# A change to a kernel

A Trainium2 kernel in raw Bass. Each change is traced through the code before it is run; then its result is given, and at the end why.

## The kernel

This version passes the check below. Parts that the changes do not touch are left out, as marked.

~~~python
from contextlib import ExitStack
import concourse.bass as bass
from concourse import mybir
P = 128
# ... lines 5 to 10 stand in the diff
RMAX = bass.bass_isa.ReduceOp.max
MAGIC = 12582912.0
BIG = 3.0e38
HEADS, TOP_K_RATIO = 4, 0.3
LN_EPS, RMS_EPS, Q_EPS = 1e-5, 1e-6, 1e-5
def build(nc, x, ctx_h, Wq, Wk, gamma_raw, w_gate, w_up, w_down, out):
    B, N, D = x.shape
    DM = ctx_h.shape[2]
    F = w_gate.shape[0]
    NT = N // P
    KD = D // P
    NU = F // 512
    KF = F // P
    TILES = B * NT
    GROUP = 2048
    K_TOP = max(1, int(N * TOP_K_RATIO))
    SIM_SCALE = 1.0 / (float(DM // HEADS) ** 0.5 * HEADS)
# ... lines 28 to 33 stand in the diff
        def sb(name, shape, dt=F32):
            return stack.enter_context(nc.sbuf_tensor(name, shape, dt))
        def ps(name, shape, dt=F32):
            return stack.enter_context(nc.psum_tensor(name, shape, dt))
        def sem(name):
            return stack.enter_context(nc.semaphore(name))
        X = sb("X", [P, B, NT, D])
        C = sb("C", [P, B, NT, DM])
        WgT = sb("WgT", [P, F // P, KD, P], BF16)
        WuT = sb("WuT", [P, F // P, KD, P], BF16)
        WdT = sb("WdT", [P, KF, D], BF16)
        identf = sb("identf", [P, P])
        onesf = sb("onesf", [P, P])
        wqk = sb("wqk", [P, 2, DM])
        M = sb("M", [P, DM])
        iota8 = sb("iota8", [P, 8])
        halfc = sb("halfc", [P, 8])
        gam = sb("gam", [P, 8])
        wsum = sb("wsum", [P, 3, 4])
        wm = sb("wm", [P, 3])
        ws = sb("ws", [P, 3])
        S0 = sb("S0", [P, 4 * GROUP])
        S1 = sb("S1", [P, 4 * GROUP])
        wq_b = sb("wq_b", [P, 2, GROUP], BF16)
# ... lines 58 to 74 stand in the diff
        mvx = sb("mvx", [P, NT, 2])
# ... lines 76 to 92 stand in the diff
        hsc = sb("hsc", [P, 8])
        qh = sb("qh", [P, 4])
        dh = sb("dh", [P, 4])
        G = [ps(f"G{k}", [P, 512]) for k in range(2)]
        U = [ps(f"U{k}", [P, 512]) for k in range(2)]
        DN = ps("DN", [P, 512])
# ... lines 99 to 104 stand in the diff
        s_xin = [sem(f"s_xin{k}") for k in range(B)]
        s_win = [[sem(f"s_win{w}_{g}") for g in range(4)] for w in range(3)]
        s_const = sem("s_const")
# ... lines 108 to 114 stand in the diff
        s_msb = sem("s_msb")
# ... lines 116 to 118 left out
        hT_ready = sem("hT_ready")
        gt_psum = sem("gt_psum")
        GT_ready = sem("GT_ready")
        sim_psum = sem("sim_psum")
        sim_ready = sem("sim_ready")
# ... lines 124 to 131 stand in the diff
        miss_ready = sem("miss_ready")
# ... lines 133 to 136 left out
        x1_ready = sem("x1_ready")
# ... lines 138 to 143 stand in the diff
        xqT_ready = [sem(f"xqT_ready{k}") for k in range(NT)]
        g_psum = sem("g_psum")
        u_psum = sem("u_psum")
        silu_done = sem("silu_done")
        mul_done = sem("mul_done")
        ssh_ready = sem("ssh_ready")
        amh_ready = sem("amh_ready")
        hcoef = sem("hcoef")
# ... lines 152 to 155 left out
        final_done = sem("final_done")
# ... lines 157 to 162 stand in the diff
            sp.dma_start(wqk[:, 0, :], Wq).then_inc(s_small, 16)
            sp.dma_start(wqk[:, 1, :], Wk).then_inc(s_small, 16)
            sp.dma_start(gam[:, 0:1], gamma_raw.to_broadcast([P, 1])).then_inc(s_small, 16)
            sp.dma_start(X[:, 0], x[0].rearrange("(t p) d -> p t d", p=P)).then_inc(s_xin[0], 16)
            for w, src in ((0, w_gate), (1, w_up)):
                for g in range(4):
                    sp.dma_start(STAGE[w][:, g * GROUP:(g + 1) * GROUP].rearrange("p (c d) -> p c d", d=D),
                                 src[g * 512:(g + 1) * 512, :].rearrange("(c p) d -> p c d", p=P)
# ... lines 171 to 191 stand in the diff
                    if a:
                        sp.wait_ge(u_psum, NU * (NT * (a - 1) + j + 1))
                    sp.dma_start_transpose(xqT[:, j], qx[:, j, :]).then_inc(xqT_ready[j], 16)
            def store(i):
# ... lines 196 to 202 stand in the diff
                sp.wait_ge(hq_ready, i + 1)
# ... lines 204 to 208 left out
            store(TILES - 2)
            store(TILES - 1)
            sp.wait_ge(s_out, 16 * TILES)
        @block.tensor
        def _(pe):
            def pre(a):
                if a:
                    pe.wait_ge(sim_ready, NT * a)
                for j in range(NT):
                    last = nc.tensor.transpose(AT[:, j * P:(j + 1) * P], C[:, a, j, :], identf[:, :])
# ... lines 219 to 253 stand in the diff
                u = NU * i + n
                if n == 0:
                    pe.wait_ge(xqT_ready[t], 16 * (b + 1))
                if u >= 2:
                    pe.wait_ge(silu_done, u - 1)
                for k in range(KD):
                    last = nc.tensor.matmul(G[u % 2][:, :], xqT[:, t, k, :], WgT[:, 4 * n:4 * n + 4, k, :],
                                            start=(k == 0), stop=(k == KD - 1))
                last.then_inc(g_psum, 1)
                if u >= 2:
                    pe.wait_ge(mul_done, u - 1)
# ... lines 265 to 267 left out
                last.then_inc(u_psum, 1)
            def down(i):
# ... lines 270 to 272 left out
                for k in range(KF):
                    last = nc.tensor.matmul(DN[:, :], hqT[:, i % 2, k, :], WdT[:, k, :],
                                            start=(k == 0), stop=(k == KF - 1))
                last.then_inc(down_psum, 1)
            pe.wait_ge(s_small, 48)
            pe.wait_ge(s_const, 5)
            nc.tensor.matmul(TR[:, 0:DM], wqk[:, 0, :], wqk[:, 1, :], start=True, stop=True).then_inc(s_m, 1)
            pe.wait_ge(s_ctx, 16)
# ... lines 281 to 307 stand in the diff
        def _(act):
# ... lines 309 to 364 stand in the diff
                act.wait_ge(g_psum, u + 1)
                if n == 0:
                    act.wait_ge(xcoef, b + 1)
                if u >= 2:
                    act.wait_ge(mul_done, u - 1)
                A(sg[:, u % 2, :], G[u % 2][:, :], ACT.Silu, scale=gsc[:, b % 2, t:t + 1]).then_inc(silu_done, 1)
            def squares(i, half):
                act.wait_ge(mul_done, NU * i + 2 * half + 2)
                if i >= 4 and half == 0:
                    act.wait_ge(hcoef, i - 3)
                A(junk_a[:, 2 * (i % 2) + half, :], h[:, i % 2, half * 1024:(half + 1) * 1024], ACT.Square,
                  accum_out=ssh[:, i % 4, half:half + 1]).then_inc(ssh_ready, 1)
            def scale_h(i):
                act.wait_ge(hcoef, i + 1)
                if i:
# ... lines 380 to 397 stand in the diff
            A(M[:, :], TR[:, 0:DM], ACT.Copy, scale=SIM_SCALE).then_inc(s_msb, 1)
            evac_hT(0)
            evac_GT(0)
# ... lines 401 to 423 stand in the diff
                        squares(i - 1, 1)
                    if n == 2:
# ... lines 426 to 433 stand in the diff
        def _(dve):
            V = nc.vector
            def sim_stats(a, js):
                for j in js:
                    dve.wait_ge(sim_ready, NT * a + j + 1)
                    V.bn_stats(bns[:, j, :], sim[:, j, :])
                dve.drain()
                for j in js:
                    last = V.bn_aggr(mvs[:, j, :], bns[:, j, :])
                last.then_inc(simstat, 1)
            def x_stats(a, js):
                if js[0] == 0:
                    dve.wait_ge(s_xin[a], 16)
                for j in js:
                    V.bn_stats(bnx[:, j, :], X[:, a, j, :])
                dve.drain()
# ... lines 450 to 472 stand in the diff
                V.tensor_reduce(miss[:, 0:1], idx, AX.X, ALU.max, apply_absolute_value=True)
                dve.drain()
                V.tensor_scalar(miss[:, 1:2], miss[:, 0:1], 4.0, None, ALU.is_gt).then_inc(miss_ready, 1)
            def threshold(a):
                V.tensor_scalar(idx, c_fin, -1.0, float(K_TOP - 1), ALU.mult, ALU.add)
                dve.drain()
                V.tensor_scalar(idx, idx, 0.0, 7.0, ALU.max, ALU.min)
# ... lines 480 to 486 left out
            def masked(a):
                for j in range(NT):
                    dve.wait_ge(sig_ready, NT * a + j + 1)
                    V.scalar_tensor_tensor(sig[:, j, :], sim[:, j, :], thr[:, j:j + 1], sig[:, j, :],
                                           ALU.is_ge, ALU.mult).then_inc(a_ready, 1)
            def x1(a):
# ... lines 493 to 534 stand in the diff
                lo, hi, mid, c, up, dl, dr = (brk[:, k:k + 1] for k in range(7))
                with dve.If(missed != 0):
                    for j in range(NT):
                        V.tensor_reduce(lo, sim[:, j, :], AX.X, ALU.min)
                        V.tensor_reduce(hi, sim[:, j, :], AX.X, ALU.max)
                        V.tensor_reduce(dl, sim[:, j, :], AX.X, ALU.max, apply_absolute_value=True)
# ... lines 541 to 545 left out
                        with dve.Fori(0, BISECTIONS):
                            V.tensor_scalar(dl, lo, 0.5, None, ALU.mult)
                            dve.drain()
                            V.scalar_tensor_tensor(mid, hi, 0.5, dl, ALU.mult, ALU.add)
                            dve.drain()
                            V.tensor_scalar(mask[:, :], sim[:, j, :], mid, None, ALU.is_ge, ALU.add, accum_out=c)
                            dve.drain()
                            V.tensor_scalar(up, c, float(K_TOP), None, ALU.is_ge)
                            V.tensor_scalar(dr, c, float(K_TOP), None, ALU.is_lt)
                            dve.drain()
# ... lines 556 to 562 stand in the diff
                dve.wait_ge(silu_done, u + 1)
# ... lines 564 to 577 stand in the diff
                dve.wait_ge(down_psum, i + 1)
                dve.wait_ge(hcoef, i + 1)
                V.scalar_tensor_tensor(X[:, b, t, :], DN[:, :], dh[:, i % 4:i % 4 + 1], X[:, b, t, :],
                                       ALU.mult, ALU.add).then_inc(final_done, 1)
            def w_scale(w):
                dve.wait_ge(s_wtot, w + 1)
                V.tensor_reduce(wm[:, w:w + 1], DN[:, 0:4], AX.X, ALU.add)
                dve.drain()
# ... lines 586 to 595 stand in the diff
                                    ALU.add, ALU.min)
                    dve.drain()
# ... lines 598 to 626 stand in the diff
        def _(pool):
            G_ = nc.gpsimd
            rsq, root, recip = halfc[:, 0:1], halfc[:, 1:2], halfc[:, 2:3]
            def bc(col, n):
                return col.to_broadcast([P, n])
            G_.memset(identf[:, :], 0.0)
# ... lines 633 to 644 left out
            def sigmoids(a, js):
                for j in js:
                    pool.wait_ge(sim_ready, NT * a + j + 1)
                    G_.tensor_scalar(sig[:, j, :], sig[:, j, :], gam[:, 2:3], gam[:, 2:3],
                                     ALU.mult, ALU.add).then_inc(sig_ready, 1)
            def first_threshold(a):
                pool.wait_ge(simstat, 2 * a + 2)
# ... lines 652 to 670 stand in the diff
                    G_.tensor_scalar(thr_t, nthr, -1.0, 0.0, ALU.mult, ALU.add).then_inc(thr_dve, 1)
            def ln_coef(a):
                pool.wait_ge(xstat, 2 * a + 2)
                G_.tensor_scalar(lnc[:, 3, :], mvx[:, :, 1], LN_EPS, 1.0, ALU.add, ALU.mult)
                pool.drain()
                G_.tensor_tensor(lnc[:, 0, :], lnc[:, 3, :], bc(rsq, NT), ALU.pow)
                pool.drain()
                G_.tensor_scalar(lnc[:, 3, :], lnc[:, 0, :], gam[:, 3:4], 0.0, ALU.mult, ALU.add)
                pool.drain()
# ... lines 680 to 689 stand in the diff
                for j in range(NT):
# ... lines 691 to 809 stand in the diff
# ... lines 810 to 828 left out
~~~

## The check

Each version is built for the chip and then run in the instruction-level simulator with its race detector on. The run must end, and the outputs must be finite and agree with the reference within bounds. A version can fail by a data race, a semaphore race, a deadlock, NaN or inf, wrong values, a read of memory that it has not written, or a refusal by the build. The simulator fills memory that was never written with NaN and refuses most reads of bytes that still belong to an earlier tile.

## Change 1, to the kernel above

~~~diff
--- before.py
+++ after.py
@@ -5,6 +5,7 @@
 F32 = mybir.dt.float32
 BF16 = mybir.dt.bfloat16
 I32 = mybir.dt.int32
+I8 = mybir.dt.int8
 ALU = mybir.AluOpType
 ACT = mybir.ActivationFunctionType
 AX = mybir.AxisListType
@@ -28,6 +29,7 @@
     AIM = K_TOP - 4.5
     START_Z = 0.525
     STEPS = (1 / 170, 1 / 250, 1 / 250, 1 / 500)
+    LEAD = 4
     BISECTIONS = 300
     assert NT == 4 and DM == P and NU == 4 and N == D == 512
     with ExitStack() as stack:
@@ -58,17 +60,19 @@
         S0b = S0[:, :].bitcast(BF16)
         hq = S0b[:, 0:2 * F].rearrange("p (a f) -> p a f", a=2)
         hqT = S0b[:, 2 * F:4 * F].rearrange("p (a k m) -> p a k m", a=2, k=KF)
-        sg = S0[:, 2 * F:2 * F + 1024].rearrange("p (a f) -> p a f", a=2)
-        junk_a = S0b[:, 4 * F + 2048:6 * F + 2048].rearrange("p (a f) -> p a f", a=4)
+        junk_w = WdT[:, :, :].rearrange("p k d -> p (k d)").rearrange("p (g f) -> p g f", g=4)
         h = S1[:, 0:2 * F].rearrange("p (a f) -> p a f", a=2)
         yh = S1[:, 2 * F:3 * F]
-        hT = sb("hT", [P, 2, N])
-        GT = sb("GT", [P, 2, N])
+        sg = S1[:, 3 * F:3 * F + 1024].rearrange("p (a f) -> p a f", a=2)
+        junk_a = S1[:, 3 * F + 1024:4 * F].bitcast(I8).rearrange("p (a f) -> p a f", a=4)
+        hT = sb("hT", [P, N])
+        GT = sb("GT", [P, N])
         sim = sb("sim", [P, NT, N])
+        xc = sb("xc", [P, NT, N])
         sig = sb("sig", [P, NT, N])
         mask = sb("mask", [P, N])
         below = sb("below", [P, N])
-        junk_s = sb("junk_s", [P, NT, N], BF16)
+        junk_s = sb("junk_s", [P, NT, N], I8)
         qx = sb("qx", [P, NT, D], BF16)
         xqT = sb("xqT", [P, NT, KD, P], BF16)
         bnx = sb("bnx", [P, NT, 6])
@@ -76,17 +80,18 @@
         bns = sb("bns", [P, NT, 6])
         mvs = sb("mvs", [P, NT, 2])
         lnc = sb("lnc", [P, 4, NT])
-        srch = sb("srch", [P, 12, NT])
-        sd, nthr, thr_t, sdg2, sdg3, cs, cnt, step_t, c_fin, idx, thr, ptmp = (srch[:, k, :] for k in range(12))
+        srch = sb("srch", [P, 8, NT])
+        sd, nthr, thr_t, cs, c_fin, idx, thr, ptmp = (srch[:, k, :] for k in range(8))
         m8 = sb("m8", [P, NT, 8])
         pick = sb("pick", [P, NT, 8])
         miss = sb("miss", [P, 2])
         flag = sb("flag", [P, 2])
         brk = sb("brk", [P, 8])
         xs = sb("xs", [P, 12, NT])
-        sumx, nmean, ssx, amx, rs, rr, inv_x, t0_x, t1_x, qsx, xs_u1, xs_u2 = (xs[:, k, :] for k in range(12))
+        sumx, nmean, ssx, amx, var_x, rr, m_x, dx, inv_x, qsx, su_x = (xs[:, k, :] for k in range(11))
         gsc = sb("gsc", [P, 2, NT])
         usc = sb("usc", [P, 2, NT])
+        su2 = sb("su2", [P, 2, NT])
         ssh = sb("ssh", [P, 4, 2])
         am4 = sb("am4", [P, 4, NU])
         amh = sb("amh", [P, 4])
@@ -99,6 +104,7 @@
         AT = ps("AT", [P, 512])
         SIM = ps("SIM", [P, 512])
         TR = ps("TR", [P, 512])
+        TRB = [TR, SIM]
         SB = [SIM, AT]
         s_small = sem("s_small")
         s_ctx = sem("s_ctx")
@@ -108,7 +114,9 @@
         s_wabs = sem("s_wabs")
         s_wtot = sem("s_wtot")
         s_wscale = sem("s_wscale")
-        s_wy = sem("s_wy")
+        s_wy_act = sem("s_wy_act")
+        s_wy_pool = sem("s_wy_pool")
+        dve_step = sem("dve_step")
         s_wq = sem("s_wq")
         s_wtg = [sem(f"s_wtg{k}") for k in range(2)]
         s_m = sem("s_m")
@@ -124,8 +132,6 @@
         sig_ready = sem("sig_ready")
         xstat = sem("xstat")
         simstat = sem("simstat")
-        lncoef = sem("lncoef")
-        lnx_ready = sem("lnx_ready")
         thr_act = sem("thr_act")
         thr_dve = sem("thr_dve")
         cnt_act = sem("cnt_act")
@@ -138,6 +144,8 @@
         xc_ready = sem("xc_ready")
         ssx_ready = sem("ssx_ready")
         amx_ready = sem("amx_ready")
+        rr_ready = sem("rr_ready")
+        qsx_ready = sem("qsx_ready")
         xcoef = sem("xcoef")
         yx_ready = sem("yx_ready")
         qx_ready = sem("qx_ready")
@@ -157,6 +165,11 @@
         s_out = sem("s_out")
         STAGE = [S0, S1, S0]
         block = stack.enter_context(nc.Block())
+        def attention_slot(attn, slot):
+            for a in range(1, B):
+                k = slot + LEAD - NU * NT * (a - 1)
+                if LEAD <= k < NU * NT + LEAD or (a > 1 and 0 <= k < LEAD):
+                    attn(a, k)
         @block.sync
         def _(sp):
             sp.dma_start(C[:, :, :, :], ctx_h.rearrange("b (t p) d -> p b t d", p=P)).then_inc(s_ctx, 16)
@@ -171,21 +184,20 @@
                                  ).then_inc(s_win[w][g], 16)
             for k in range(1, B):
                 sp.dma_start(X[:, k], x[k].rearrange("(t p) d -> p t d", p=P)).then_inc(s_xin[k], 16)
-            n = 0
-            for w, dst in ((0, WgT), (1, WuT), (2, None)):
+            def w_transposes(w, dst):
                 for g in range(4):
+                    n = 4 * w + g
                     sp.wait_ge(s_wq, n + 1)
                     if n >= 1:
                         sp.wait_ge(s_wtg[(n - 1) % 2], 16 * ((n - 1) // 2 + 1))
                     if w < 2:
                         o = dst[:, 4 * g:4 * g + 4].rearrange("p c k m -> p (c k) m")
                     else:
-                        o = WdT[:, :, g * P:(g + 1) * P]
+                        o = dst[:, :, g * P:(g + 1) * P]
                     sp.dma_start_transpose(o, wq_b[:, n % 2, :]).then_inc(s_wtg[n % 2], 16)
                     if w == 0:
                         sp.dma_start(S0[:, g * GROUP:(g + 1) * GROUP],
                                      w_down[g * P:(g + 1) * P, :]).then_inc(s_win[2][g], 16)
-                    n += 1
             def xq(a):
                 for j in range(NT):
                     sp.wait_ge(qx_ready, NT * a + j + 1)
@@ -196,7 +208,10 @@
                 sp.wait_ge(final_done, i + 1)
                 b, t = divmod(i, NT)
                 sp.dma_start(out[b, t * P:(t + 1) * P, :], X[:, b, t, :]).then_inc(s_out, 16)
+            w_transposes(0, WgT)
+            w_transposes(1, WuT)
             xq(0)
+            w_transposes(2, WdT)
             for i in range(TILES):
                 if i % NT == NT - 1 and i + 1 < TILES:
                     xq(i // NT + 1)
@@ -219,35 +234,36 @@
                 last.then_inc(ctxT_psum, 1)
             def pre_g(a):
                 pe.wait_ge(hT_ready, a + 1)
-                nc.tensor.matmul(AT[:, :], M[:, :], hT[:, a % 2, :], start=True, stop=True).then_inc(gt_psum, 1)
+                nc.tensor.matmul(AT[:, :], M[:, :], hT[:, :], start=True, stop=True).then_inc(gt_psum, 1)
             def sims(a, js):
                 for j in js:
                     if j == js[0]:
                         pe.wait_ge(GT_ready, a + 1)
                     if j >= 2:
                         pe.wait_ge(sim_ready, NT * a + j - 1)
-                    elif a:
-                        pe.wait_ge(sim_ready, NT * a)
-                    nc.tensor.matmul(SB[j % 2][:, :], GT[:, a % 2, j * P:(j + 1) * P], hT[:, a % 2, :],
+                    elif a and j == 0:
+                        pe.wait_ge(x1_ready, NT * a)
+                    nc.tensor.matmul(SB[j % 2][:, :], GT[:, j * P:(j + 1) * P], hT[:, :],
                                      start=True, stop=True).then_inc(sim_psum, 1)
             def a_transposes(a):
                 pe.wait_ge(a_ready, NT * a + NT)
                 for j in range(NT):
-                    if NT * a + j:
-                        pe.wait_ge(x1_ready, NT * a + j)
+                    if NT * a + j >= 2:
+                        pe.wait_ge(x1_ready, NT * a + j - 1)
                     for s in range(NT):
-                        last = nc.tensor.transpose(TR[:, s * P:(s + 1) * P], sig[:, s, j * P:(j + 1) * P], identf[:, :])
+                        last = nc.tensor.transpose(TRB[j % 2][:, s * P:(s + 1) * P], sig[:, s, j * P:(j + 1) * P],
+                                                   identf[:, :])
                     last.then_inc(aT_psum, 1)
-            def attn(a, s):
-                if s == 0:
+            def attn(a, k):
+                if k == 0:
                     sims(a, (0, 1))
-                if s == 1:
+                elif k == 1:
                     sims(a, (2, 3))
-                if s == 8 and a + 1 < B:
+                elif k == 8 and a + 1 < B:
                     pre(a + 1)
-                if s == 9 and a + 1 < B:
+                elif k == 10 and a + 1 < B:
                     pre_g(a + 1)
-                if s == 14:
+                elif k == 15:
                     a_transposes(a)
             def gate_up(i, n):
                 b, t = divmod(i, NT)
@@ -281,27 +297,32 @@
             pre(0)
             pe.wait_ge(s_msb, 1)
             pre_g(0)
-            sims(0, (0, 1))
-            sims(0, (2, 3))
-            for w in range(3):
-                if w == 2:
-                    for s in range(2, 14):
-                        attn(0, s)
+            attn(0, 0)
+            attn(0, 1)
+            def w_total(w):
                 pe.wait_ge(s_wabs, 4 * (w + 1))
                 if w:
                     pe.wait_ge(s_wscale, w)
                 nc.tensor.matmul(DN[:, 0:4], onesf[:, :], wsum[:, w, :], start=True, stop=True).then_inc(s_wtot, 1)
-            attn(0, 14)
-            pe.wait_ge(s_wtg[0], 16 * 6)
-            pe.wait_ge(s_wtg[1], 16 * 6)
+            w_total(0)
+            w_total(1)
+            attn(0, 8)
+            attn(0, 10)
+            attn(0, 15)
+            attn(1, 0)
+            attn(1, 1)
+            w_total(2)
+            pe.wait_ge(s_wtg[0], 16 * 4)
+            pe.wait_ge(s_wtg[1], 16 * 4)
             for i in range(TILES):
-                b, t = divmod(i, NT)
                 for n in range(NU):
                     gate_up(i, n)
                     if n == 1 and i >= 2:
+                        if i == 2:
+                            pe.wait_ge(s_wtg[0], 16 * 6)
+                            pe.wait_ge(s_wtg[1], 16 * 6)
                         down(i - 2)
-                    if b + 1 < B:
-                        attn(b + 1, NU * t + n)
+                    attention_slot(attn, NU * i + n)
             down(TILES - 2)
             down(TILES - 1)
         @block.scalar
@@ -309,56 +330,38 @@
             A = nc.scalar.activation
             def evac_hT(a):
                 act.wait_ge(ctxT_psum, a + 1)
-                A(hT[:, a % 2, :], AT[:, :], ACT.Copy).then_inc(hT_ready, 1)
+                A(hT[:, :], AT[:, :], ACT.Copy).then_inc(hT_ready, 1)
             def evac_GT(a):
                 act.wait_ge(gt_psum, a + 1)
-                A(GT[:, a % 2, :], AT[:, :], ACT.Copy).then_inc(GT_ready, 1)
+                A(GT[:, :], AT[:, :], ACT.Copy).then_inc(GT_ready, 1)
             def sims(a, js):
                 for j in js:
                     act.wait_ge(sim_psum, NT * a + j + 1)
-                    if a:
-                        act.wait_ge(qx_ready, NT * (a - 1) + j + 1)
+                    if a and j == 0:
                         act.wait_ge(aT_psum, NT * a)
                         act.wait_ge(w_ready, NT * a)
                     A(sim[:, j, :], SB[j % 2][:, :], ACT.Copy)
                     A(sig[:, j, :], SB[j % 2][:, :], ACT.Tanh, scale=0.5).then_inc(sim_ready, 1)
-            def counts(a, r, js):
-                for j in js:
-                    if j == js[0]:
-                        act.wait_ge(thr_act, 2 * a + r + 1)
+            def counts(a, r):
+                act.wait_ge(thr_act, 4 * a + r + 1)
+                for j in range(NT):
                     A(junk_s[:, j, :], sim[:, j, :], ACT.Sign, bias=nthr[:, j:j + 1],
                       accum_out=cs[:, j:j + 1]).then_inc(cnt_act, 1)
-            def lnx(a, js):
-                act.wait_ge(lncoef, a + 1)
-                for j in js:
-                    A(X[:, a, j, :], X[:, a, j, :], ACT.Identity, bias=lnc[:, 2, j:j + 1],
-                      scale=lnc[:, 1, j:j + 1]).then_inc(lnx_ready, 1)
             def x_squares(a):
                 for j in range(NT):
                     act.wait_ge(xc_ready, NT * a + j + 1)
-                    A(junk_s[:, j, :], sim[:, j, :], ACT.Square, accum_out=ssx[:, j:j + 1]).then_inc(ssx_ready, 1)
-            def x_scale(a):
-                act.wait_ge(xcoef, a + 1)
-                act.wait_ge(amx_ready, NT * a + NT)
-                for j in range(NT):
-                    A(sim[:, j, :], sim[:, j, :], ACT.Identity, bias=halfc[:, 3:4],
-                      scale=qsx[:, j:j + 1]).then_inc(yx_ready, 1)
-            def attn(a, s):
-                if s < 2:
-                    sims(a, (2 * s, 2 * s + 1))
-                elif s in (3, 4):
-                    counts(a, 0, (2 * (s - 3), 2 * (s - 3) + 1))
-                elif s in (5, 6):
-                    counts(a, 1, (2 * (s - 5), 2 * (s - 5) + 1))
-                elif s in (7, 8):
-                    lnx(a, (2 * (s - 7), 2 * (s - 7) + 1))
-                elif s == 9 and a + 1 < B:
+                    A(junk_s[:, j, :], xc[:, j, :], ACT.Square, accum_out=ssx[:, j:j + 1]).then_inc(ssx_ready, 1)
+            def attn(a, k):
+                if k < 2:
+                    sims(a, (2 * k, 2 * k + 1))
+                elif k in (3, 5, 7, 9):
+                    counts(a, (k - 3) // 2)
+                elif k == 10 and a + 1 < B:
                     evac_hT(a + 1)
-                elif s == 10 and a + 1 < B:
+                elif k == 12 and a + 1 < B:
                     evac_GT(a + 1)
-                elif s == 15:
+                elif k == 16:
                     x_squares(a)
-                    x_scale(a)
             def silu(i, n):
                 b, t = divmod(i, NT)
                 u = NU * i + n
@@ -380,18 +383,16 @@
                     act.wait_ge(hq_ready, i)
                 A(yh, h[:, i % 2, :], ACT.Identity, bias=halfc[:, 3:4],
                   scale=qh[:, i % 4:i % 4 + 1]).then_inc(yh_ready, 1)
-            def w_abs(w):
-                for g in range(4):
+            def w_abs(w, groups):
+                for g in groups:
                     act.wait_ge(s_win[w][g], 16)
-                    A(wabs_out(g), STAGE[w][:, g * GROUP:(g + 1) * GROUP], ACT.Abs,
+                    A(junk_w[:, g, :], STAGE[w][:, g * GROUP:(g + 1) * GROUP], ACT.Abs,
                       accum_out=wsum[:, w, g:g + 1]).then_inc(s_wabs, 1)
-            def wabs_out(g):
-                return WdT[:, 4 * g:4 * g + 4, :].rearrange("p k d -> p (k d)")
-            def w_scale(w):
+            def w_scale(w, groups):
                 act.wait_ge(s_wscale, w + 1)
-                for g in range(4):
+                for g in groups:
                     seg = STAGE[w][:, g * GROUP:(g + 1) * GROUP]
-                    A(seg, seg, ACT.Identity, bias=halfc[:, 3:4], scale=ws[:, w:w + 1]).then_inc(s_wy, 1)
+                    A(seg, seg, ACT.Identity, bias=halfc[:, 3:4], scale=ws[:, w:w + 1]).then_inc(s_wy_act, 1)
             act.wait_ge(s_small, 48)
             A(gam[:, 1:2], gam[:, 0:1], ACT.Tanh, scale=0.5).then_inc(s_gam, 1)
             act.wait_ge(s_m, 1)
@@ -401,23 +402,24 @@
             attn(0, 0)
             attn(0, 1)
             act.wait_ge(s_const, 5)
-            w_abs(0)
-            w_scale(0)
             attn(0, 3)
-            attn(0, 4)
-            w_abs(1)
+            w_scale(0, (0,))
             attn(0, 5)
-            attn(0, 6)
-            w_scale(1)
+            w_scale(0, (1,))
             attn(0, 7)
-            attn(0, 8)
+            w_abs(1, (0, 1))
             attn(0, 9)
+            w_abs(1, (2, 3))
+            w_scale(1, (0, 1))
             attn(0, 10)
-            w_abs(2)
-            w_scale(2)
-            attn(0, 15)
+            attn(0, 12)
+            w_abs(2, (0, 1))
+            attn(0, 16)
+            w_abs(2, (2, 3))
+            attn(1, 0)
+            attn(1, 1)
+            attn(1, 3)
             for i in range(TILES):
-                b, t = divmod(i, NT)
                 for n in range(NU):
                     silu(i, n)
                     if n == 0 and i:
@@ -426,8 +428,7 @@
                         squares(i, 0)
                         if i:
                             scale_h(i - 1)
-                    if b + 1 < B:
-                        attn(b + 1, NU * t + n)
+                    attention_slot(attn, NU * i + n)
             squares(TILES - 1, 1)
             scale_h(TILES - 1)
         @block.vector
@@ -450,23 +451,27 @@
                 for j in js:
                     last = V.bn_aggr(mvx[:, j, :], bnx[:, j, :])
                 last.then_inc(xstat, 1)
-            def counts(a, r, js):
-                for j in js:
-                    V.tensor_scalar(mask[:, :], sim[:, j, :], thr_t[:, j:j + 1], None, ALU.is_ge, ALU.add,
-                                    accum_out=cnt[:, j:j + 1])
-                    dve.drain()
-            def update(r):
-                V.scalar_tensor_tensor(step_t, cnt, AIM, (sdg2, sdg3)[r - 2], ALU.subtract, ALU.mult)
-                dve.drain()
-                V.tensor_tensor(thr_t, thr_t, step_t, ALU.add)
-                dve.drain()
-            def rank8(j, t_col):
-                V.tensor_scalar(mask[:, :], sim[:, j, :], t_col, None, ALU.is_ge, ALU.add,
-                                accum_out=c_fin[:, j:j + 1])
-                dve.drain()
-                V.scalar_tensor_tensor(below[:, :], mask[:, :], -BIG, sim[:, j, :], ALU.mult, ALU.add)
-                dve.drain()
-                V.max(m8[:, j, :], below[:, :])
+            chain = [0]
+            def mark(ins):
+                ins.then_inc(dve_step, 1)
+                chain[0] += 1
+                return chain[0]
+            def rank_count(j, t_col):
+                return mark(V.tensor_scalar(mask[:, :], sim[:, j, :], t_col, None, ALU.is_ge, ALU.add,
+                                            accum_out=c_fin[:, j:j + 1]))
+            def rank_below(j):
+                return mark(V.scalar_tensor_tensor(below[:, :], mask[:, :], -BIG, sim[:, j, :], ALU.mult, ALU.add))
+            def rank_max(j):
+                return mark(V.max(m8[:, j, :], below[:, :]))
+            def rank(a, j, between):
+                if j == 0:
+                    dve.wait_ge(thr_dve, a + 1)
+                n = rank_count(j, thr_t[:, j:j + 1])
+                between()
+                dve.wait_ge(dve_step, n)
+                n = rank_below(j)
+                dve.wait_ge(dve_step, n)
+                rank_max(j)
             def note_misses(a):
                 V.tensor_scalar(idx, c_fin, AIM, None, ALU.subtract)
                 dve.drain()
@@ -493,42 +498,49 @@
                 for j in range(NT):
                     dve.wait_ge(w_ready, NT * a + j + 1)
                     dve.wait_ge(aT_psum, NT * a + j + 1)
-                    V.scalar_tensor_tensor(X[:, a, j, :], TR[:, :], 1.0, X[:, a, j, :], ALU.mult, ALU.add,
+                    V.scalar_tensor_tensor(X[:, a, j, :], TRB[j % 2][:, :], 1.0, X[:, a, j, :], ALU.mult, ALU.add,
                                            accum_out=sumx[:, j:j + 1]).then_inc(x1_ready, 1)
             def x_absmax(a):
                 for j in range(NT):
                     dve.wait_ge(xc_ready, NT * a + j + 1)
-                    V.tensor_reduce(amx[:, j:j + 1], sim[:, j, :], AX.X, ALU.max,
-                                    apply_absolute_value=True).then_inc(amx_ready, 1)
-            def attn(a, s):
-                if s in (1, 2):
-                    sim_stats(a, (2 * s - 2, 2 * s - 1))
-                elif s in (3, 4):
-                    x_stats(a, (2 * s - 6, 2 * s - 5))
-                elif s in (7, 8):
-                    if s == 7:
-                        dve.wait_ge(thr_dve, a + 1)
-                    counts(a, 2, (2 * s - 14, 2 * s - 13))
-                    if s == 8:
-                        update(2)
-                elif s in (9, 10):
-                    counts(a, 3, (2 * s - 18, 2 * s - 17))
-                    if s == 10:
-                        update(3)
-                elif s in (11, 12):
-                    for j in (2 * s - 22, 2 * s - 21):
-                        rank8(j, thr_t[:, j:j + 1])
-                    if s == 12:
+                    V.tensor_reduce(amx[:, j:j + 1], xc[:, j, :], AX.X, ALU.max, apply_absolute_value=True)
+                dve.drain()
+            def x_coef(a):
+                dve.wait_ge(rr_ready, a + 1)
+                V.tensor_tensor(m_x, rr, amx, ALU.mult)
+                dve.drain()
+                V.tensor_scalar(dx, m_x, Q_EPS, 1.0 / 127.0, ALU.max, ALU.mult)
+                dve.drain()
+                V.reciprocal(inv_x, dx)
+                dve.drain()
+                V.tensor_tensor(qsx, rr, inv_x, ALU.mult).then_inc(qsx_ready, 1)
+                V.tensor_scalar(gsc[:, a % 2, :], dx, wm[:, 0:1], None, ALU.mult)
+                V.tensor_scalar(usc[:, a % 2, :], dx, wm[:, 1:2], None, ALU.mult)
+                dve.drain()
+                V.scalar_tensor_tensor(su2[:, a % 2, :], usc[:, a % 2, :], 1.0 / F, usc[:, a % 2, :],
+                                       ALU.mult, ALU.mult).then_inc(xcoef, 1)
+            def attn(a, k, between=None):
+                if k == 1:
+                    sim_stats(a, (0, 1))
+                elif k == 2:
+                    sim_stats(a, (2, 3))
+                elif k in (4, 6):
+                    x_stats(a, (k - 4, k - 3))
+                elif k in (10, 11, 12, 13):
+                    rank(a, k - 10, between or (lambda: None))
+                    if k == 13:
                         dve.drain()
                         note_misses(a)
-                elif s == 13:
+                elif k == 14:
                     general_path(a)
                     threshold(a)
                     masked(a)
-                elif s == 14:
+                elif k == 15:
                     x1(a)
-                elif s == 15:
+                elif k == 16:
                     x_absmax(a)
+                elif k == 17:
+                    x_coef(a)
             def general_path(a):
                 dve.wait_ge(flag_ready, a + 1)
                 missed = dve.value_load(flag[0:1, 0:1].bitcast(I32))
@@ -556,7 +568,12 @@
                             V.copy_predicated(lo, up.bitcast(I32), mid)
                             V.copy_predicated(hi, dr.bitcast(I32), mid)
                             dve.drain()
-                        rank8(j, hi)
+                        V.tensor_scalar(mask[:, :], sim[:, j, :], hi, None, ALU.is_ge, ALU.add,
+                                        accum_out=c_fin[:, j:j + 1])
+                        dve.drain()
+                        V.scalar_tensor_tensor(below[:, :], mask[:, :], -BIG, sim[:, j, :], ALU.mult, ALU.add)
+                        dve.drain()
+                        V.max(m8[:, j, :], below[:, :])
                         dve.drain()
             def mul(i, n):
                 u = NU * i + n
@@ -564,14 +581,14 @@
                 dve.wait_ge(u_psum, u + 1)
                 if n == 0 and i >= 2:
                     dve.wait_ge(yh_ready, i - 1)
-                seg = h[:, i % 2, n * 512:(n + 1) * 512]
-                V.tensor_tensor(seg, U[u % 2][:, :], sg[:, u % 2, :], ALU.mult).then_inc(mul_done, 1)
-                dve.drain()
-                V.tensor_reduce(am4[:, i % 4, n:n + 1], seg, AX.X, ALU.max, apply_absolute_value=True)
+                V.tensor_tensor(h[:, i % 2, n * 512:(n + 1) * 512], U[u % 2][:, :], sg[:, u % 2, :],
+                                ALU.mult).then_inc(mul_done, 1)
+            def h_absmax(i, n):
+                dve.wait_ge(mul_done, NU * i + n + 1)
+                V.tensor_reduce(am4[:, i % 4, n:n + 1], h[:, i % 2, n * 512:(n + 1) * 512], AX.X, ALU.max,
+                                apply_absolute_value=True)
                 if n == NU - 1:
                     dve.drain()
-                    if i >= 4:
-                        dve.wait_ge(hcoef, i - 3)
                     V.tensor_reduce(amh[:, i % 4:i % 4 + 1], am4[:, i % 4, :], AX.X, ALU.max).then_inc(amh_ready, 1)
             def final(i):
                 b, t = divmod(i, NT)
@@ -586,10 +603,18 @@
                 V.tensor_scalar(wm[:, w:w + 1], wm[:, w:w + 1], 1.0 / (F * D), Q_EPS, ALU.mult, ALU.max)
                 dve.drain()
                 V.reciprocal(ws[:, w:w + 1], wm[:, w:w + 1]).then_inc(s_wscale, 1)
-            def w_quant(w):
-                for g in range(4):
+            def w_abs(w, groups):
+                for g in groups:
+                    dve.wait_ge(s_win[w][g], 16)
+                    V.tensor_reduce(wsum[:, w, g:g + 1], STAGE[w][:, g * GROUP:(g + 1) * GROUP], AX.X, ALU.add,
+                                    apply_absolute_value=True).then_inc(s_wabs, 1)
+            def w_quant(w, groups):
+                for g in groups:
                     n = 4 * w + g
-                    dve.wait_ge(s_wy, n + 1)
+                    if w < 2 and g < 2:
+                        dve.wait_ge(s_wy_act, 2 * w + g + 1)
+                    else:
+                        dve.wait_ge(s_wy_pool, (2 * w + g - 1) if w < 2 else (4 + g + 1))
                     if n >= 2:
                         dve.wait_ge(s_wtg[n % 2], 16 * (n // 2))
                     V.tensor_scalar(wq_b[:, n % 2, :], STAGE[w][:, g * GROUP:(g + 1) * GROUP], -MAGIC, 1.0,
@@ -598,29 +623,38 @@
                     V.tensor_scalar(wq_b[:, n % 2, :], wq_b[:, n % 2, :], -1.0, None, ALU.max).then_inc(s_wq, 1)
             attn(0, 1)
             attn(0, 2)
-            attn(0, 3)
             attn(0, 4)
+            attn(0, 6)
+            w_abs(0, range(4))
             w_scale(0)
-            w_quant(0)
+            w_quant(0, range(4))
+            for k in range(10, 13):
+                attn(0, k)
             w_scale(1)
-            attn(0, 7)
-            attn(0, 8)
-            w_quant(1)
-            for s in range(9, 13):
-                attn(0, s)
-            w_scale(2)
             attn(0, 13)
             attn(0, 14)
-            w_quant(2)
+            w_quant(1, (0, 1))
             attn(0, 15)
+            w_quant(1, (2, 3))
+            attn(0, 16)
+            attn(0, 17)
+            attn(1, 1)
+            attn(1, 2)
+            w_scale(2)
             for i in range(TILES):
-                b, t = divmod(i, NT)
                 for n in range(NU):
+                    u = NU * i + n
                     mul(i, n)
+                    before = (lambda: h_absmax((u - 1) // NU, (u - 1) % NU)) if u else (lambda: None)
+                    ranked = any(10 <= u + LEAD - NU * NT * (a - 1) < 14 for a in range(1, B))
+                    if not ranked:
+                        before()
                     if n == 2 and i >= 2:
                         final(i - 2)
-                    if b + 1 < B:
-                        attn(b + 1, NU * t + n)
+                    attention_slot(lambda a, k: attn(a, k, before), u)
+                    if u < 4:
+                        w_quant(2, (u,))
+            h_absmax(TILES - 1, NU - 1)
             final(TILES - 2)
             final(TILES - 1)
         @block.gpsimd
@@ -652,19 +686,17 @@
                 G_.tensor_tensor(sd, mvs[:, :, 1], bc(root, NT), ALU.pow)
                 pool.drain()
                 G_.tensor_scalar(ptmp, sd, -START_Z, 0.0, ALU.mult, ALU.add)
-                G_.tensor_scalar(sdg2, sd, STEPS[2], 0.0, ALU.mult, ALU.add)
-                G_.tensor_scalar(sdg3, sd, STEPS[3], 0.0, ALU.mult, ALU.add)
                 pool.drain()
                 G_.tensor_tensor(nthr, ptmp, mvs[:, :, 0], ALU.subtract).then_inc(thr_act, 1)
             def update(a, r):
-                pool.wait_ge(cnt_act, NT * (2 * a + r) + NT)
+                pool.wait_ge(cnt_act, NT * (4 * a + r) + NT)
                 g = STEPS[r] / 2
                 G_.tensor_scalar(ptmp, cs, N - 2 * AIM, g, ALU.add, ALU.mult)
                 pool.drain()
                 G_.tensor_tensor(ptmp, ptmp, sd, ALU.mult)
                 pool.drain()
                 last = G_.tensor_tensor(nthr, nthr, ptmp, ALU.subtract)
-                if r == 0:
+                if r < 3:
                     last.then_inc(thr_act, 1)
                 else:
                     pool.drain()
@@ -680,10 +712,15 @@
                 G_.tensor_scalar(lnc[:, 1, :], lnc[:, 3, :], 1.0, 1.0, ALU.mult, ALU.add)
                 G_.tensor_tensor(lnc[:, 2, :], lnc[:, 3, :], mvx[:, :, 0], ALU.mult)
                 pool.drain()
-                G_.tensor_scalar(lnc[:, 2, :], lnc[:, 2, :], -1.0, 0.0, ALU.mult, ALU.add).then_inc(lncoef, 1)
+                G_.tensor_scalar(lnc[:, 2, :], lnc[:, 2, :], -1.0, 0.0, ALU.mult, ALU.add)
+                pool.drain()
+            def lnx(a, js):
+                for j in js:
+                    G_.tensor_scalar(X[:, a, j, :], X[:, a, j, :], lnc[:, 1, j:j + 1], lnc[:, 2, j:j + 1],
+                                     ALU.mult, ALU.add)
             def add_a(a):
-                for j in range(NT):
-                    pool.wait_ge(lnx_ready, NT * a + j + 1)
+                pool.drain()
+                for j in range(NT):
                     pool.wait_ge(a_ready, NT * a + j + 1)
                     G_.tensor_tensor(X[:, a, j, :], X[:, a, j, :], sig[:, j, :], ALU.add).then_inc(w_ready, 1)
             def centre(a):
@@ -691,119 +728,111 @@
                     pool.wait_ge(x1_ready, NT * a + j + 1)
                     G_.tensor_scalar(nmean[:, j:j + 1], sumx[:, j:j + 1], -1.0 / D, 0.0, ALU.mult, ALU.add)
                     pool.drain()
-                    G_.tensor_scalar(sim[:, j, :], X[:, a, j, :], nmean[:, j:j + 1], 1.0,
+                    G_.tensor_scalar(xc[:, j, :], X[:, a, j, :], nmean[:, j:j + 1], 1.0,
                                      ALU.add, ALU.mult).then_inc(xc_ready, 1)
-            def x_coef(a):
+            def x_rr(a):
                 pool.wait_ge(ssx_ready, NT * a + NT)
-                pool.wait_ge(amx_ready, NT * a + NT)
-                G_.tensor_scalar(t0_x, ssx, 1.0 / D, 0.0, ALU.mult, ALU.add)
-                pool.drain()
-                G_.tensor_scalar(t1_x, t0_x, LN_EPS, 1.0, ALU.add, ALU.mult)
-                pool.drain()
-                G_.tensor_tensor(rs, t1_x, bc(rsq, NT), ALU.pow)
-                pool.drain()
-                G_.tensor_tensor(xs_u1, rs, rs, ALU.mult)
-                pool.drain()
-                G_.tensor_tensor(xs_u1, xs_u1, t0_x, ALU.mult)
-                pool.drain()
-                G_.tensor_scalar(xs_u1, xs_u1, RMS_EPS, 1.0, ALU.add, ALU.mult)
-                pool.drain()
-                G_.tensor_tensor(xs_u2, xs_u1, bc(rsq, NT), ALU.pow)
-                pool.drain()
-                G_.tensor_tensor(rr, rs, xs_u2, ALU.mult)
-                pool.drain()
-                G_.tensor_tensor(t1_x, rr, amx, ALU.mult)
-                pool.drain()
-                G_.tensor_scalar(t1_x, t1_x, Q_EPS, None, ALU.max)
-                pool.drain()
-                G_.tensor_tensor(inv_x, t1_x, bc(recip, NT), ALU.pow)
-                G_.tensor_scalar(xs_u1, t1_x, 1.0 / 127.0, 0.0, ALU.mult, ALU.add)
-                pool.drain()
-                G_.tensor_tensor(xs_u2, rr, inv_x, ALU.mult)
-                if a >= 2:
-                    pool.wait_ge(hcoef, NT * (a - 1))
-                    pool.wait_ge(silu_done, NU * NT * (a - 1))
-                G_.tensor_scalar(gsc[:, a % 2, :], xs_u1, wm[:, 0:1], 0.0, ALU.mult, ALU.add)
-                G_.tensor_scalar(usc[:, a % 2, :], xs_u1, wm[:, 1:2], 0.0, ALU.mult, ALU.add)
-                pool.drain()
-                G_.tensor_scalar(qsx, xs_u2, 127.0, 0.0, ALU.mult, ALU.add).then_inc(xcoef, 1)
+                G_.tensor_scalar(var_x, ssx, (1.0 + RMS_EPS) / D, LN_EPS * RMS_EPS, ALU.mult, ALU.add)
+                pool.drain()
+                G_.tensor_tensor(rr, var_x, bc(rsq, NT), ALU.pow).then_inc(rr_ready, 1)
             def x_round(a):
-                for j in range(NT):
-                    pool.wait_ge(yx_ready, NT * a + j + 1)
+                pool.wait_ge(qsx_ready, a + 1)
+                for j in range(NT):
+                    G_.tensor_scalar(xc[:, j, :], xc[:, j, :], qsx[:, j:j + 1], MAGIC, ALU.mult, ALU.add)
+                    pool.drain()
                     if a:
                         pool.wait_ge(xqT_ready[j], 16 * a)
-                    G_.tensor_scalar(qx[:, j, :], sim[:, j, :], -MAGIC, 1.0, ALU.add, ALU.mult).then_inc(qx_ready, 1)
+                    G_.tensor_scalar(qx[:, j, :], xc[:, j, :], -MAGIC, 1.0, ALU.add, ALU.mult).then_inc(qx_ready, 1)
             def any_miss(a):
                 pool.wait_ge(miss_ready, a + 1)
                 G_.partition_all_reduce(flag[:, 0:1], miss[:, 1:2], P, RMAX).then_inc(flag_ready, 1)
-            def attn(a, s):
-                if s == 1:
+            def attn(a, k):
+                if k == 1:
                     sigmoids(a, (0, 1))
-                elif s == 2:
+                elif k == 2:
                     sigmoids(a, (2, 3))
                     first_threshold(a)
-                elif s == 4:
-                    update(a, 0)
-                elif s == 5:
+                elif k in (3, 5, 7, 9):
+                    update(a, (k - 3) // 2)
+                elif k == 8:
                     ln_coef(a)
-                elif s == 6:
-                    update(a, 1)
-                elif s == 12:
+                elif k in (10, 12):
+                    lnx(a, (k - 10, k - 9))
+                elif k == 13:
                     any_miss(a)
-                elif s == 13:
+                elif k == 14:
                     add_a(a)
-                elif s == 14:
+                elif k == 15:
                     centre(a)
-                elif s == 15:
-                    x_coef(a)
+                elif k == 16:
+                    x_rr(a)
+                elif k == 18:
                     x_round(a)
             def h_coef(i):
                 b, t = divmod(i, NT)
                 c = i % 4
-                su = usc[:, b % 2, t:t + 1]
-                k = [hsc[:, n:n + 1] for n in range(8)]
+                su, su2f = usc[:, b % 2, t:t + 1], su2[:, b % 2, t:t + 1]
+                v0, v1, r, sr, m, inv = (hsc[:, n:n + 1] for n in range(6))
+                if t == 0:
+                    pool.wait_ge(xcoef, b + 1)
                 pool.wait_ge(ssh_ready, 2 * i + 2)
+                G_.tensor_scalar(v0, ssh[:, c, 0:1], su2f, RMS_EPS, ALU.mult, ALU.add)
+                pool.drain()
+                G_.tensor_scalar(v1, ssh[:, c, 1:2], su2f, v0, ALU.mult, ALU.add)
+                pool.drain()
+                G_.tensor_tensor(r, v1, rsq, ALU.pow)
+                pool.drain()
+                G_.tensor_tensor(sr, r, su, ALU.mult)
+                pool.drain()
                 pool.wait_ge(amh_ready, i + 1)
-                G_.tensor_tensor(k[0], ssh[:, c, 0:1], ssh[:, c, 1:2], ALU.add)
-                pool.drain()
-                G_.tensor_scalar(k[1], k[0], su, su, ALU.mult, ALU.mult)
-                G_.tensor_tensor(k[5], amh[:, c:c + 1], su, ALU.mult)
-                pool.drain()
-                G_.tensor_scalar(k[2], k[1], 1.0 / F, RMS_EPS, ALU.mult, ALU.add)
-                pool.drain()
-                G_.tensor_tensor(k[3], k[2], rsq, ALU.pow)
-                pool.drain()
-                G_.tensor_tensor(k[6], k[5], k[3], ALU.mult)
-                G_.tensor_tensor(k[4], k[3], su, ALU.mult)
-                pool.drain()
-                G_.tensor_scalar(k[6], k[6], Q_EPS, None, ALU.max)
-                pool.drain()
-                G_.tensor_tensor(k[7], k[6], recip, ALU.pow)
+                G_.tensor_scalar(m, amh[:, c:c + 1], sr, Q_EPS, ALU.mult, ALU.max)
+                pool.drain()
+                G_.tensor_tensor(inv, m, recip, ALU.pow)
                 if i >= 4:
                     pool.wait_ge(final_done, i - 3)
-                G_.tensor_scalar(dh[:, c:c + 1], k[6], 1.0 / 127.0, wm[:, 2:3], ALU.mult, ALU.mult)
-                pool.drain()
-                G_.tensor_scalar(qh[:, c:c + 1], k[7], k[4], 127.0, ALU.mult, ALU.mult).then_inc(hcoef, 1)
+                G_.tensor_scalar(dh[:, c:c + 1], m, 1.0 / 127.0, wm[:, 2:3], ALU.mult, ALU.mult)
+                pool.drain()
+                G_.tensor_scalar(qh[:, c:c + 1], inv, sr, 127.0, ALU.mult, ALU.mult).then_inc(hcoef, 1)
             def h_round(i):
                 pool.wait_ge(yh_ready, i + 1)
                 if i >= 2:
                     pool.wait_ge(hqT_ready[i % 2], 16 * (i // 2))
                 G_.tensor_scalar(hq[:, i % 2, :], yh, -MAGIC, 1.0, ALU.add, ALU.mult).then_inc(hq_ready, 1)
-            for s in range(13):
-                attn(0, s)
+            def w_scale(w, groups):
+                pool.wait_ge(s_wscale, w + 1)
+                for g in groups:
+                    seg = STAGE[w][:, g * GROUP:(g + 1) * GROUP]
+                    G_.tensor_scalar(seg, seg, ws[:, w:w + 1], MAGIC, ALU.mult, ALU.add).then_inc(s_wy_pool, 1)
+            attn(0, 1)
+            attn(0, 2)
+            attn(0, 3)
+            w_scale(0, (2,))
+            attn(0, 5)
+            w_scale(0, (3,))
+            attn(0, 7)
+            attn(0, 8)
+            attn(0, 9)
+            attn(0, 10)
+            attn(0, 12)
+            w_scale(1, (2, 3))
             attn(0, 13)
             attn(0, 14)
-            pool.wait_ge(s_wscale, 3)
             attn(0, 15)
+            attn(0, 16)
+            attn(0, 18)
+            attn(1, 1)
+            attn(1, 2)
+            attn(1, 3)
+            w_scale(2, range(4))
             for i in range(TILES):
-                b, t = divmod(i, NT)
                 for n in range(NU):
                     if n == 1 and i:
                         h_coef(i - 1)
-                    if n == 2 and i:
+                    if n == 3 and i:
+                        if i == 1:
+                            pool.wait_ge(s_wq, 12)
                         h_round(i - 1)
-                    if b + 1 < B:
-                        attn(b + 1, NU * t + n)
+                    attention_slot(attn, NU * i + n)
             h_coef(TILES - 1)
             h_round(TILES - 1)
 _INS = ["x", "ctx_512", "L0_xattn_Wq", "L0_xattn_Wk", "L0_xattn_gamma_raw", "L0_ffn_w_gate", "L0_ffn_w_up",
~~~

### Trace

1. Hunks in order.
- `I8`, `LEAD = 4`.
- `sg` and `junk_a` move from S0 to S1. `junk_w` lies over WdT, hT/GT are single, `xc` is new, `junk_s` is int8.
- `srch` is 8 rows; `xs` is renamed; `su2` is new.
- `TRB = [TR, SIM]`. New semaphores are s_wy_act, s_wy_pool, dve_step, rr_ready and qsx_ready; s_wy, lncoef and lnx_ready go.
- `attention_slot` is added.
- SP: w_down transposes follow xq(0).
- PE: waits on x1_ready, k-numbered slots, `w_total`.
- ACT: four count rounds, split w_abs/w_scale, no lnx or x_scale.
- DVE: `rank` with dve_step, x_coef, delayed `h_absmax`, w_abs(0), w_quant(2) in the loop.
- Pool: lnx, x_rr, x_round, shorter h_coef, w_scale.

2. Layout, F = 2048. h is S1 0:4096 and yh 4096:6144. sg is 6144:7168, and junk_a 7168:8192, which is 4096 bytes = 4 x 1024 int8. No overlap. hq is S0 0:2048 and hqT S0 2048:4096 in fp32 words.

3. Space per partition is B*10240 plus the rest. Weights 49152, S0/S1 65536, wq_b 8192, identf/onesf/wqk/M 2560, hT/GT 4096, sim/xc/sig 24576, mask/below 4096, junk_s 2048, qx/xqT 8192 and small tiles about 1400 give 169848. B is not printed. At B = 4 the total is 210808, under the about 208 KiB that the Trainium skill's SBUF page leaves as usable. Growth is xc +8192, hT/GT -4096, junk_s -2048, near +2 KiB.

4. Can silu(0,0) overwrite w_up in S1 while it is still needed? It waits `xcoef` 1. DVE issues w_quant(1,(2,3)) before attn(0,17), whose drains precede the increment. Closed. junk_a waits mul_done, later still. hq over S0: `pool.wait_ge(s_wq, 12)` at i = 1, n = 3 covers all w_down quantising. hqT follows hq_ready.

5. junk_w over WdT: ACT writes it in w_abs(1) and w_abs(2). The first WdT transpose is n = 8, behind s_wq 9. That needs w_scale(2), s_wtot 3 and s_wabs 12. Closed.

6. s_wabs now has two incrementing engines. Can ACT's w_abs(1) meet `wait_ge(s_wabs, 4)`? ACT issues `w_scale(0,(0,))` first, which waits s_wscale 1. That needs s_wtot 1, after s_wabs 4 from DVE. Ordered.

7. Weight-scale counts. s_wy_act: w0 g0,g1 = 1,2; w1 = 3,4; formula 2w+g+1 agrees. s_wy_pool: w0 g2,g3 = 1,2; w1 = 3,4 by 2w+g-1; w2 = 5..8 by 4+g+1. Pool issues them in that order. PE waits s_wtg >= 64 on each, meaning n = 0..7. Transpose n = 8 is issued after n = 7 had waited s_wtg[0] 64 and n = 8 itself waits s_wtg[1] 64, so later increments cannot stand in. 96 at i = 2 covers n = 8..11.

8. Prelude deadlock? DVE: sim stats, x stats, w_abs(0), w_scale(0), w_quant(0). w_quant g = 2 needs Pool after update(0,0), which needs ACT attn(0,3), then thr_act 1, then simstat 2: satisfied. Ranks need thr_dve 1, from Pool attn(0,9), which needs ACT attn(0,9). Of the weight waits, ACT has passed only s_wscale 1 and s_win[1] for groups 0 and 1 by then. ACT w_scale(1) needs DVE w_scale(1), issued after rank 12. Its s_wtot 2 needs s_wabs 8 from ACT before that wait. Pool w_scale(1) precedes any_miss, and DVE w_scale(1) precedes attn(0,13). PE pre_g(1) waits ACT attn(0,10). x_squares waits centre; attn(1,3) waits Pool attn(1,2). w_quant(2,0) waits Pool w_scale(2), after update(1,0), fed by ACT attn(1,3). No cycle.

9. Slots. For a = 1, slot 0 gives k = 4 and slot 15 gives k = 19. For a = 2, slot 12 gives k = 0, slot 16 gives k = 4. The prelude issues k 0,1 on PE, 0,1,3 on ACT, 1,2 on DVE and 1,2,3 on Pool for a = 1, so none is missing. At slot 12 PE sims(2) wait x1_ready 8, from DVE slot 11; its inputs are PE a_transposes at slot 11 and Pool add_a at slot 10. At slot 13 DVE x_coef(1) waits Pool x_rr at slot 12. SP xq(1) waits u_psum 16, already past before gate_up(4,0) needs it.

10. PSUM. a_transposes a = 1: j = 0 in TR waits x1_ready 3, its last reader j = 2 of a = 0; j = 1 in SIM waits 4. Sims(a) j = 0 in SIM wait x1_ready 4a; j = 1 in AT is behind GT_ready. First use of SIM at a = 0, j = 1 follows a_ready 4, which implies all sim_ready. No two engines share a bank without a wait between them.

11. hT/GT single: pre(a+1) waits sim_ready 4(a+1), so all sims of a have ended before evac_hT. evac_GT follows gt_psum, later on PE. Overwriting sim/sig: ACT waits aT_psum 4a (implying masked) and w_ready 4a. Closed.

12. DVE rank without drains: rank_count gets n = 1, below 2, max 3, next count 4. The second below waits 4, covering max 3, so `below` is safe. The next count rewrites mask after its reader was waited for. The Trainium skill says such a semaphore removes the stale read in a same-engine read-after-write on VectorE.

13. h_absmax(u-1) waits mul_done u, already covered by issued muls. At u = 6..9 it runs once inside `between`, otherwise once from `before()`; u = 4 handles tile 0's last part, before Pool h_coef(0) at slot 5. The dropped hcoef wait on amh: at u = 4i+4 DVE has passed final(i-2), which waits hcoef i-1, beyond the i-3 needed.

14. Dropped waits on gsc/usc for a >= 2: x_coef(2) is at slot 29. DVE has passed silu_done 30 and final(4), hcoef 5, so the b = 0 readers are done. gsc is complete by the drain before su2 increments xcoef. qsx, rr, ssx and xc each have their old reader behind qsx_ready or ssx_ready before Pool rewrites them.

15. Pool: lnx reads lnc after the final drain in ln_coef; add_a starts with a drain. mvx for a+1 is rewritten after DVE saw thr_dve, which Pool raises after ln_coef. wm[:,2] is behind s_wscale 3 in w_scale(2).

16. Arithmetic. 1/sqrt(var(1+RMS)+LN*RMS) equals the old rs*rms product. qsx = rr*127/m, gsc = dx*wm. v1 = (ssh0+ssh1)*usc^2/F + eps, m and qh as before. Weight rounding is scale then +MAGIC, as before.

17. int8 junk outputs of Square can exceed 127. No reader exists, and the ScalarE accumulator adds fp32 results by the skill's table page. How an out-of-range cast is treated, the Trainium skill does not say.

18. No fault stands. The riskiest new access is sg over the w_up staging, closed by `act.wait_ge(xcoef, b + 1)`. The undrained ranks are closed by `dve.wait_ge(dve_step, n)`. What remains open is the int8 saturation and the unprinted lines. The forecast is a pass.

Verdict before the run: it passes the check (chance of passing: 77 in 100).

### Result

The version passed the check.

## Why change 1 passed

A near version deadlocked:

~~~text
DeadlockException: Deadlock detected!
simulate(): machine quiescent with 58 timeline(s) still parked — deadlock:
  core 0 I-1388: parked on SemWait { wait: SyncWait { sync_type: semaphore, id: 121, ant_name: Some("s_wscale"), wait_mode: sem_ge_imm, wait_value: Some(2), wait_reg: None }, receive_overhead_ns: 8 }
  core 0 I-1961: parked on SemWait { wait: SyncWait { sync_type: semaphore, id: 145, ant_name: Some("flag_ready"), wait_mode: sem_ge_imm, wait_value: Some(1), wait_reg: None }, receive_overhead_ns: 11 }
[cut]
~~~

From that version to this one:

~~~diff
--- before.py
+++ after.py
@@ -185,7 +185,7 @@
             for k in range(1, B):
                 sp.dma_start(X[:, k], x[k].rearrange("(t p) d -> p t d", p=P)).then_inc(s_xin[k], 16)
-            n = 0
-            for w, dst in ((0, WgT), (1, WuT), (2, None)):
+            def w_transposes(w, dst):
                 for g in range(4):
+                    n = 4 * w + g
                     sp.wait_ge(s_wq, n + 1)
                     if n >= 1:
@@ -194,10 +194,9 @@
                         o = dst[:, 4 * g:4 * g + 4].rearrange("p c k m -> p (c k) m")
                     else:
-                        o = WdT[:, :, g * P:(g + 1) * P]
+                        o = dst[:, :, g * P:(g + 1) * P]
                     sp.dma_start_transpose(o, wq_b[:, n % 2, :]).then_inc(s_wtg[n % 2], 16)
                     if w == 0:
                         sp.dma_start(S0[:, g * GROUP:(g + 1) * GROUP],
                                      w_down[g * P:(g + 1) * P, :]).then_inc(s_win[2][g], 16)
-                    n += 1
             def xq(a):
                 for j in range(NT):
@@ -210,5 +209,8 @@
                 b, t = divmod(i, NT)
                 sp.dma_start(out[b, t * P:(t + 1) * P, :], X[:, b, t, :]).then_inc(s_out, 16)
+            w_transposes(0, WgT)
+            w_transposes(1, WuT)
             xq(0)
+            w_transposes(2, WdT)
             for i in range(TILES):
                 if i % NT == NT - 1 and i + 1 < TILES:
@@ -627,8 +629,9 @@
             w_scale(0)
             w_quant(0, range(4))
-            for k in range(10, 14):
+            for k in range(10, 13):
                 attn(0, k)
+            w_scale(1)
+            attn(0, 13)
             attn(0, 14)
-            w_scale(1)
             w_quant(1, (0, 1))
             attn(0, 15)
~~~

The easiest place to break was the DVE prelude. Pool runs `w_scale(1, (2, 3))`, which waits `s_wscale` 2, before `attn(0, 13)`, whose `any_miss` raises `flag_ready` 1. DVE waits for that flag in `general_path`, inside `attn(0, 14)`. This version puts DVE's `w_scale(1)`, the source of `s_wscale` 2, before `attn(0, 13)`.

The near version had it after `attn(0, 14)`. Its message shows I-1388 parked on `s_wscale` 2, likely Pool's or ACT's scaling, and I-1961 on `flag_ready` 1, DVE's wait: a cycle by the code's program order.

The SP lines remove a second cycle. With `for w, dst in ((0, WgT), (1, WuT), (2, None))` ahead of `xq(0)`, SP waits `s_wq` 9. DVE gives that only in `w_quant(2, (u,))` after `mul(0, 0)`, which needs PE's gate output and so `xqT_ready[0]` from `xq(0)`. Now `xq(0)` comes before `w_transposes(2, WdT)`. The visible message does not show this cycle, and a version with it alone was not run.

`s_wtot` 2 closes too: ACT issues both parts of `w_abs(1, ...)` before its own `s_wscale` 2 wait. The rule is in the code: a wait must not stand, on its own queue, ahead of what its increment depends on.

The trace in hindsight. The forecast was right, and step 8 decided it: "DVE w_scale(1) precedes attn(0,13)", with Pool's `w_scale(1)` ahead of `any_miss`, is exactly the order the near run broke. Its "No cycle" left out SP: it never tested `xq(0)` against the w_down transposes, whose `s_wq` 9 comes only after `mul(0, 0)`. The conclusion holds, by the SP order in this version.

Step 14 is false where it has Pool rewrite `qsx` and `ssx`. DVE rewrites `qsx` in `x_coef`, behind `rr_ready`, which Pool raises for the next batch only after `x_round` has read the old values. ACT rewrites `ssx` in `x_squares`, behind `xc_ready`, which Pool raises for the next batch only after `x_rr` has read them. What the step says of `rr` and `xc` holds, and its conclusion stands. Step 13 names only batch 1: with B above 2, `h_absmax` also runs inside `between` at u = 22..25. The other counts in steps 7, 9, 12, 13 and 14 agree with the code. Step 3 assumes B = 4 and "about 1400" bytes of small tiles, since B is not printed. The pass settles the space doubt, and in the simulator the int8 `junk_s` and `junk_a` doubts, not the chip's cast behaviour.

To carry over. When weight preparation is interleaved with attention across several in-order queues, trace for each wait everything its increment depends on, including the queue that only issues DMAs, and check that no link stands behind the wait.
